# A change to a kernel

A Trainium2 kernel in raw Bass. Each change is traced through the code before it is run; then its result is given, and at the end why.

## The inputs

From the reference program:

~~~python
kernel_name = 'mk_flamingo_gated_d2_seqx_r8_9a86ac'
~~~

The reference program's inputs, by name, type and shape:

~~~text
x: float32 [4, 256, 256]
ctx_512: float32 [4, 256, 64]
g_xattn: float32 [2]
g_ffn: float32 [2]
L0_xattn_W0: float32 [8, 64, 32]
L0_xattn_a_self0: float32 [8, 32]
L0_xattn_a_neigh0: float32 [8, 32]
L0_xattn_b0: float32 [8, 32]
L0_xattn_W1: float32 [8, 256, 32]
L0_xattn_a_self1: float32 [8, 32]
L0_xattn_a_neigh1: float32 [8, 32]
L0_xattn_b1: float32 [8, 32]
L0_ffn_gate_w: float32 [704, 256]
L0_ffn_up_w: float32 [704, 256]
L0_ffn_down_w: float32 [256, 704]
L0_ffn_gate_s: float32 [704]
L0_ffn_up_s: float32 [704]
L0_ffn_down_s: float32 [256]
L1_xattn_Wq: float32 [64, 64]
L1_xattn_Wk: float32 [64, 64]
L1_xattn_gamma_raw: float32 []
L1_ffn_gate_w: float32 [8, 256]
L1_ffn_w1: float32 [8, 512, 256]
L1_ffn_w2: float32 [8, 256, 512]
L1_ffn_w3: float32 [8, 512, 256]
~~~

## The kernel

This version passes the check below. Parts that the changes do not touch are left out, as marked.

~~~python
from contextlib import ExitStack
import concourse.bass as bass
from concourse import mybir
F32, I32, U32, BF16 = mybir.dt.float32, mybir.dt.int32, mybir.dt.uint32, mybir.dt.bfloat16
ALU = mybir.AluOpType
ACT = mybir.ActivationFunctionType
AX = mybir.AxisListType
P = 128
B, N, C = 4, 256, 256
T = B * N // P
D = 64
H, FO = 8, 32
# ... lines 13 to 30 left out
BIG = 1e10
LEAD, ULPS, LOGIT = 2e4, 2.0 ** -21, 2000.0
def rows(ap):
# ... lines 34 to 36 left out
    flat = ap if len(ap.shape) == 1 else ap.rearrange("a b -> (a b)")
    return flat.rearrange("(a n) -> a n", a=1).to_broadcast([P, n])
def build(nc, x_in, ctxT_in, g_xattn, g_ffn, gamma, w0_in, w0T_in, b0_in, w1_in, w1T_in, a_in, b1_in,
          gw_in, uw_in, dw_in, gs_in, us_in, ds_in, wq_in, wk_in, rg_in, e1_in, e3_in, e2_in,
          out, force_general=False):
    xn3_dram = nc.dram_tensor("xn3_rows", [B * N, C], F32, kind="Internal").ap()
    ctx = ExitStack()
    with ctx:
        def sb(name, shape, dt=F32):
            return ctx.enter_context(nc.sbuf_tensor(name, shape, dt))
        def sem(name):
            return ctx.enter_context(nc.semaphore(name))
# ... lines 49 to 52 left out
        before = sb("before", [P, P])
# ... lines 54 to 71 left out
        e3 = sb("e3", [P, E * 1024])
# ... lines 73 to 158 left out
        which = ecmp[:, 0:T * 16 // E, :].rearrange("p a b -> p (a b)").rearrange("p (t n) -> p t n", t=T)
        eblk = sb("eblk", [P, NL])
        eoff = sb("eoff", [P, NL], I32)
        blocks = sb("blocks", [P, 2], I32)
        run = sb("run", [P, E, T])
        same_e = sb("same_e", [P, E, T])
        slf = sb("slf", [P, 2 * T])
        sli = sb("sli", [P, 2 * T], I32)
        sji = sb("sji", [P, 2 * T], I32)
        spi = sb("spi", [P, 2 * T], I32)
        sjf = sb("sjf", [P, 2 * T])
        spf = sb("spf", [P, 2 * T])
        RH = sb("RH", [P, 6, 2 * T, NL], BF16)
        places = sb("places", [P, 2 * T, P], BF16)
        parts = sb("parts", [P, 3, 2 * T], BF16)
        rest = sb("rest", [P, 2 * T])
        lst = sb("lst", [P, NL])
        tokens = sb("tokens", [P, NL])
        idsu = sb("idsu", [P, NL], U32)
        coef = sb("coef", [P, NL])
        gidx = [sb(f"gidx{q}", [P, 1], U32) for q in range(2)]
        sidx = [sb(f"sidx{q}", [P, 1], U32) for q in range(2)]
        xg = [zc[:, q * C:(q + 1) * C] for q in range(2)]
        hh = [hT[:, q, :] for q in range(2)]
        hhT = [hT[:, 2 + q, :] for q in range(2)]
        yv = [hT[:, 4, q * C:(q + 1) * C] for q in range(2)]
        xgT = [hT[:, 5, q * C:(q + 1) * C].rearrange("p (k n) -> p k n", k=2) for q in range(2)]
        x_loaded = [sem(f"x_loaded{h}") for h in range(2)]
        ctx_loaded = sem("ctx_loaded")
        b1_loaded = sem("b1_loaded")
        qk_loaded = sem("qk_loaded")
        gates_loaded = sem("gates_loaded")
        logits_loaded = sem("logits_loaded")
        gat_loaded = sem("gat_loaded")
        ffn_loaded = sem("ffn_loaded")
        router_loaded = sem("router_loaded")
        experts_loaded = sem("experts_loaded")
        consts = sem("consts")
        gates_tanh = sem("gates_tanh")
        dve_done = sem("dve_done")
        act_done = sem("act_done")
        pool_done = sem("pool_done")
        pool_passed = sem("pool_passed")
        var_ready = sem("var_ready")
        rstd_ready = sem("rstd_ready")
        qk_done = sem("qk_done")
        qk_copied = sem("qk_copied")
        sim_done = sem("sim_done")
        sim_copied = sem("sim_copied")
        sig_ready = sem("sig_ready")
        row_var_ready = sem("row_var_ready")
        row_dev_ready = sem("row_dev_ready")
        guess_ready = sem("guess_ready")
        row_counted = sem("row_counted")
        found_ready = sem("found_ready")
        lost_counted = sem("lost_counted")
        lost_ready = sem("lost_ready")
        full_search = sem("full_search")
        a2_ready = sem("a2_ready")
        a2T_done = sem("a2T_done")
        x3_ready = sem("x3_ready")
        wa_done = sem("wa_done")
        wa_copied = sem("wa_copied")
        scales_ready = sem("scales_ready")
        st0_done = sem("st0_done")
        st0_copied = sem("st0_copied")
        hot_ready = sem("hot_ready")
        hotT_done = sem("hotT_done")
        hotT_copied = sem("hotT_copied")
        twiceT_done = sem("twiceT_done")
        twiceT_copied = sem("twiceT_copied")
        h0_done = sem("h0_done")
        h0_exp = sem("h0_exp")
        h0_less = sem("h0_less")
        h0_ready = sem("h0_ready")
        feat_done = sem("feat_done")
        feat_ready = sem("feat_ready")
        feat_exp = sem("feat_exp")
        feat_less = sem("feat_less")
        token_ready = sem("token_ready")
# ... lines 239 to 245 stand in the diff
        flag_ready = sem("flag_ready")
        general = [sem(f"general{h}") for h in range(2)]
        xn_ready = sem("xn_ready")
        xnT_done = sem("xnT_done")
        xnT_copied = sem("xnT_copied")
        ffn_g_done = sem("ffn_g_done")
        ffn_u_done = sem("ffn_u_done")
        ffn_silu = sem("ffn_silu")
        ffn_h_ready = sem("ffn_h_ready")
        down_done = sem("down_done")
        down_read = sem("down_read")
        rows_stored = sem("rows_stored")
        out_stored = sem("out_stored")
        scores_done = sem("scores_done")
        scores_read = sem("scores_read")
        d_ready = sem("d_ready")
        ek_ready = sem("ek_ready")
        onehots_ready = sem("onehots_ready")
        count_done = sem("count_done")
        rank_done = sem("rank_done")
        rh_ready = sem("rh_ready")
        ph_ready = sem("ph_ready")
        eoff_ready = sem("eoff_ready")
        blocks_ready = sem("blocks_ready")
        list_done = sem("list_done")
        list_ready = sem("list_ready")
        coef_ready = sem("coef_ready")
        gidx_set = sem("gidx_set")
        gathered = [sem(f"gathered{q}") for q in range(2)]
        xgT_done = sem("xgT_done")
        xgT_copied = sem("xgT_copied")
        up1_done = sem("up1_done")
        up3_done = sem("up3_done")
        silu_ready = sem("silu_ready")
        gated = sem("gated")
        hhT_done = sem("hhT_done")
        hhT_copied = sem("hhT_copied")
        y_done = sem("y_done")
        y_scaled = sem("y_scaled")
        sidx_set = sem("sidx_set")
        scattered = [sem(f"scattered{q}") for q in range(2)]
        CONSTS = 18
        OUT_BANK = 4
        FLAG_BANK = (3, 7)
        FFN_TURN_BANK = (2, 6)
        HOT_BANK = (4, 0)
        WARM_UP, WARM_UP_FFN = 14, 8
        PARTS = ((0, HT), (HT, HT // 2), (HT + HT // 2, HT // 2))
        TURN_BANK = (6, 0, 2)
        SCHEDULE = [("hidden", 0), ("queries", 0), ("logits", 0), ("hidden_elu", 0), ("pick", 0), ("graph_hot", 0),
                    ("graph_feat", 0), ("graph_twice", 0), ("sims", 0), ("graph_elu", 0), ("gates", 0), ("lead", 0),
                    ("logit_check", 0), ("graph_out", 0), ("pick", 1), ("graph_check", 0), ("add_graph", 0),
                    ("hidden", 1), ("graph_hot", 1), ("norm_ffn", 0), ("graph_twice", 1), ("hidden_elu", 1),
                    ("graph_feat", 1), ("turn_ffn", 0), ("graph_elu", 1), ("lead", 1), ("logit_check", 1),
                    ("scales", 0), ("ffn_up", 0, 0), ("ffn_up", 0, 1),
                    ("graph_out", 1), ("graph_check", 1), ("add_graph", 1), ("norm_ffn", 1),
                    ("ffn_up", 0, 2), ("spread", 0), ("ffn_up", 0, 3), ("count", 0), ("turn_ffn", 1),
                    ("ffn_up", 0, 4), ("move", 1), ("count", 1), ("ffn_up", 0, 5), ("move", 2),
                    ("ffn_down", 0), ("ffn_up", 1, 0), ("sigmoids", 0), ("attn_stats", 0),
                    ("lost", 0), ("keep", 0), ("keep", 1), ("kept", 0), ("ffn_up", 1, 1),
                    ("attn", 0), ("moe_stats", 0), ("norm_moe", 0),
                    ("ffn_up", 1, 2), ("ffn_up", 1, 3), ("turn_moe", 0), ("ffn_up", 1, 4),
                    ("router", 0), ("choices", 0), ("ffn_up", 1, 5), ("kept", 1), ("ffn_down", 1), ("attn_stats", 1),
                    ("ffn_down", 2), ("attn_stats", 2), ("attn", 1), ("attn", 2), ("moe_stats", 1),
                    ("moe_stats", 2), ("norm_moe", 1), ("turn_moe", 1), ("turn_moe", 2), ("norm_moe", 2),
                    ("router", 1), ("router", 2), ("choices", 1), ("choices", 2)]
        order = lambda names: {stage: n for n, stage in enumerate(s for s in SCHEDULE if s[0] in names)}
        LN = order(("norm_ffn", "attn_stats", "moe_stats"))
        XT = order(("turn_ffn", "turn_moe"))
        HEAD_STEPS = 12
        PRE_STEPS, MID_STEPS, POST_STEPS = 3, 7, 5
        BATCH_STEPS = PRE_STEPS + MID_STEPS + POST_STEPS + 2 * H * HEAD_STEPS
        def pairs_in_use(engine):
            engine.wait_ge(blocks_ready, 1)
            return engine.value_load(blocks[0:1, 1:2], min_val=PAIRS_MIN, max_val=PAIRS_MAX)
        block = ctx.enter_context(nc.Block())
        @block.sync
        def _(sp):
            xv = x_in.rearrange("(t p) c -> p t c", p=P)
            sp.dma_start(ctxT[:, :], ctxT_in).then_inc(ctx_loaded, 16)
# ... lines 326 to 362 left out
        def _(pool):
# ... lines 364 to 404 left out
            def lead_check(h):
# ... lines 406 to 408 left out
                for n in range(2):
                    ins = pool.tensor_tensor(lead[:, n, :], top[:, cols, n], gmv[:, cols, 0], ALU.subtract)
# ... lines 411 to 414 left out
                own(pool.tensor_scalar(lead[:, 0:2, :], lead[:, 0:2, :], 1.0, BIG, ALU.subtract, ALU.mult))
                pool.tensor_scalar(lead[:, 2, :], lead[:, 0, :], ULPS, None, ALU.mult)
                own(pool.tensor_tensor(lead[:, 1, :], lead[:, 0, :], lead[:, 1, :], ALU.subtract))
                pool.tensor_tensor(lead[:, 0, :], lead[:, 1, :], lead[:, 2, :], ALU.add)
                own(pool.tensor_tensor(lead[:, 1, :], lead[:, 1, :], lead[:, 2, :], ALU.subtract))
                pool.tensor_scalar(good[:, h, 0:2 * HT], lead[:, 0:2, :].rearrange("p a t -> p (a t)"), LEAD, None,
                                   ALU.is_gt).then_inc(lead_ready, 1)
            def hidden_elu(h):
                for k in range(2):
                    pool.wait_ge(h0_exp, 2 * h + k + 1)
                    pool.tensor_scalar(z[h][:, k * HN:(k + 1) * HN], z[h][:, k * HN:(k + 1) * HN], 1.0, 1.0,
                                       ALU.min, ALU.subtract).then_inc(h0_less, 1)
            def graph_elu(h):
                for p in range(2):
                    pool.wait_ge(feat_exp, 2 * h + p + 1)
                    pool.tensor_scalar(z[h][:, p * HN:(p + 1) * HN], z[h][:, p * HN:(p + 1) * HN], 1.0, 1.0,
                                       ALU.min, ALU.subtract).then_inc(feat_less, 1)
# ... lines 432 to 651 left out
        def _(dve):
# ... lines 653 to 680 left out
            def spread(h):
# ... lines 682 to 689 left out
                own(dve.scalar_tensor_tensor(out=guess[:, :], in0=row_dev[:, :], scalar=-GUESS, in1=row_mv[:, :, 0],
                                             op0=ALU.mult, op1=ALU.subtract))
                dve.tensor_copy(bar[:, 0, :], guess[:, :]).then_inc(guess_ready, 1)
            def move(n):
# ... lines 694 to 697 left out
                own(dve.tensor_tensor(guess[:, :], guess[:, :], step[:, :], ALU.subtract))
                dve.tensor_copy(bar[:, n, :], guess[:, :]).then_inc(guess_ready, 1)
            def below():
# ... lines 701 to 733 left out
                dve.tensor_scalar(found[:, 1, 1:2], found[:, 1, 0:1], -1.0, 1.0 if not force_general else 2.0,
# ... lines 735 to 767 left out
                    dve.wait_ge(sig_ready, 1)
                for t in range(h * HT, (h + 1) * HT):
                    dve.scalar_tensor_tensor(out=a2[:, t, :], in0=sim[:, t, :], scalar=bar[:, 3, t:t + 1],
                                             in1=a2[:, t, :], op0=ALU.is_ge, op1=ALU.mult).then_inc(a2_ready, 1)
            def pick(h):
                dve.wait_ge(x_loaded[h], 16)
                for t in range(h * HT, (h + 1) * HT):
                    n = mark(dve.max(out=top[:, t, :], in_=x[:, t, :]))
                after(n)
                for t in range(h * HT, (h + 1) * HT):
                    dve.tensor_scalar(hot[:, t, :], x[:, t, :], top[:, t, 0:1], None, ALU.is_ge)\
                       .then_inc(hot_ready, 1)
            def lead_stats(h):
                for i in range(HT):
                    ins = dve.bn_stats(gstat[:, i, :], x[:, h * HT + i, :])
                own(ins)
                for i in range(HT):
                    ins = dve.bn_aggr(gmv[:, h * HT + i, :], gstat[:, i, :])
                own(ins)
                dve.tensor_scalar(gveps[:, h * HT:(h + 1) * HT], gmv[:, h * HT:(h + 1) * HT, 1], EPS, None, ALU.add)\
                   .then_inc(picked_var, 1)
            def scales(h):
                dve.wait_ge(gates_tanh, 1)
                own(dve.tensor_scalar(cc[:, 0:1], tg[:, 4:5], 0.5, 0.5, ALU.mult, ALU.add))
                own(dve.tensor_scalar(cc[:, 1:2], cc[:, 0:1], -1.0, 1.0, ALU.mult, ALU.add))
                own(dve.tensor_tensor(cc[:, 2:3], cc[:, 1:2], tg[:, 1:2], ALU.mult))
                own(dve.tensor_scalar(cc[:, 3:4], cc[:, 0:1], tg[:, 1:2], 0.25, ALU.mult, ALU.mult))
                dve.wait_ge(ffn_loaded, 16 * 7)
                dve.tensor_scalar(dsr[:, :], dsr[:, :], tg[:, 2:3], None, ALU.mult).then_inc(scales_ready, 1)
            def hidden_elu(h):
                for k in range(2):
                    dve.wait_ge(h0_less, 2 * h + k + 1)
                    dve.scalar_tensor_tensor(out=h0T[k][:, h * HN:(h + 1) * HN], in0=PS[:, 6 + k, :],
                                             scalar=b0[:, k:k + 1], in1=z[h][:, k * HN:(k + 1) * HN],
                                             op0=ALU.add, op1=ALU.max).then_inc(h0_ready, 1)
            def graph_feat(h):
                if h == 0:
                    dve.wait_ge(b1_loaded, 16 * 2)
                for i in range(HT):
                    dve.wait_ge(feat_done, HT * h + i + 1)
                    dve.tensor_tensor(feat[:, h * HT + i, :], PS[:, 6 + i % 2, 0:WX], b1x[:, :], ALU.add)\
                       .then_inc(feat_ready, 1)
            def logit_check(h):
                dve.wait_ge(feat_ready, HT * (h + 1))
                dve.wait_ge(st0_copied, 1)
                n = HT * 2 * H
                own(dve.scalar_tensor_tensor(out=gsm[:, 0:n].rearrange("p (t n) -> p t n", t=HT),
                                             in0=half(st0, h), scalar=-1.0, in1=half(st0, h),
                                             op0=ALU.mult, op1=ALU.max))
                own(dve.scalar_tensor_tensor(out=gsm[:, n:2 * n].rearrange("p (t n) -> p t n", t=HT),
                                             in0=half(feat, h)[:, :, H * FO:WX], scalar=-1.0,
                                             in1=half(feat, h)[:, :, H * FO:WX],
                                             op0=ALU.mult, op1=ALU.max))
                own(dve.tensor_scalar(good[:, h, 2 * HT:2 * HT + 2 * n], gsm[:, :], LOGIT, None, ALU.is_le))
                dve.wait_ge(lead_ready, h + 1)
                own(dve.tensor_reduce(gmin[:, h, 0:1], good[:, h, :], AX.X, ALU.min))
                dve.tensor_scalar(gmin[:, h, 1:2], gmin[:, h, 0:1], -1.0, 1.0 if not force_general else 2.0,
                                  ALU.mult, ALU.add).then_inc(good_ready, 1)
            def graph_elu(h):
                for p in range(2):
                    t = h * HT + 2 * p
                    dve.wait_ge(feat_less, 2 * h + p + 1)
                    dve.tensor_tensor(feat[:, t:t + 2, 0:C], feat[:, t:t + 2, 0:C],
                                      z[h][:, p * HN:(p + 1) * HN].rearrange("p (t c) -> p t c", t=2),
                                      ALU.max).then_inc(token_ready, 1)
            def add_graph(h):
                if h == 0:
                    dve.wait_ge(gates_tanh, 1)
                for p in range(2):
                    t = h * HT + 2 * p
                    dve.wait_ge(out1_done, 2 * h + p + 1)
                    xp = x[:, t:t + 2, :].rearrange("p t c -> p (t c)")
                    dve.scalar_tensor_tensor(out=xp, in0=PS[:, OUT_BANK + p, :], scalar=tg[:, 0:1], in1=xp,
                                             op0=ALU.mult, op1=ALU.add).then_inc(graph_over, 1)
                    dve.wait_ge(graph_over, 2 * h + p + 1)
                    for i in range(2):
                        ins = dve.bn_stats(stat[:, 2 * p + i, :], x[:, t + i, :])
                own(ins)
            def general_path(h):
                g = general[h]
# ... lines 848 to 858 stand in the diff
                def heads(start, at, b):
                    with dve.Fori(0, H) as hd:
                        k = start + hd * HEAD_STEPS + at
                        dve.wait_ge(g, k)
                        for m in range(2):
                            ins = dve.tensor_scalar(gD[:, m, :], ident[:, :],
                                                    gfeat[:, m, bass.ds(hd + (H * FO + H), 1)], None, ALU.mult)
                        ins.then_inc(g, 1)
                        dve.wait_ge(g, k + 2)
                        for m in range(2):
                            ins = dve.tensor_scalar(gEa[:, m, :], PS[:, 6, 0:N],
                                                    gfeat[:, m, bass.ds(hd + H * FO, 1)], None, ALU.add)
                        ins.then_inc(g, 1)
                        dve.wait_ge(g, k + 3)
                        dve.scalar_tensor_tensor(out=gEb[:, :, :], in0=gEa[:, :, :], scalar=0.2, in1=gEa[:, :, :],
                                                 op0=ALU.mult, op1=ALU.max).then_inc(g, 1)
                        dve.wait_ge(g, k + 4)
                        dve.tensor_tensor(gEb[:, :, :].rearrange("p a b -> p (a b)"),
                                          gEb[:, :, :].rearrange("p a b -> p (a b)"),
                                          mask.rearrange("p a b -> p (a b)")[:, bass.ds(b * (2 * N), 2 * N)],
                                          ALU.add).then_inc(g, 1)
                        dve.wait_ge(g, k + 5)
                        dve.tensor_reduce(gnm[:, :], gEb[:, :, :], AX.X, ALU.max, negate=True).then_inc(g, 1)
                        dve.wait_ge(g, k + 7)
                        dve.reciprocal(grs[:, :], gsum[:, :]).then_inc(g, 1)
                        dve.wait_ge(g, k + 9)
                        dve.tensor_copy(gEb[:, :, :], PS[:, 7, :].rearrange("p (a b) -> p a b", a=2)).then_inc(g, 1)
                        dve.wait_ge(g, k + 11)
                        for m in range(2):
                            ins = dve.tensor_scalar(gout[:, m, bass.ds(hd * FO, FO)],
                                                    PS[:, 6, m * FO:(m + 1) * FO], grs[:, m:m + 1], None, ALU.mult)
                        ins.then_inc(g, 1)
                with dve.Fori(0, 2) as b:
                    start = b * BATCH_STEPS + 1
                    dve.wait_ge(g, start)
                    dve.tensor_copy(gctxT[:, :], ctxT[:, bass.ds(b * N + h * HN, N)]).then_inc(g, 1)
                    dve.wait_ge(g, start + 2)
                    dve.tensor_copy(gfeat[:, :, :], PS[:, 6:8, 0:WX]).then_inc(g, 1)
                    heads(start, PRE_STEPS, b)
                    k = start + (PRE_STEPS + H * HEAD_STEPS)
                    dve.wait_ge(g, k + 1)
                    for m in range(2):
                        ins = dve.tensor_scalar(gEa[:, m, :], PS[:, 6, m * N:(m + 1) * N], b0[:, m:m + 1], 0.0,
                                                ALU.add, ALU.min)
                    ins.then_inc(g, 1)
                    dve.wait_ge(g, k + 3)
                    dve.tensor_scalar(gEa[:, :, :], gEb[:, :, :], -1.0, None, ALU.add).then_inc(g, 1)
                    dve.wait_ge(g, k + 4)
                    for m in range(2):
                        ins = dve.scalar_tensor_tensor(out=gout[:, m, :], in0=PS[:, 6, m * N:(m + 1) * N],
                                                       scalar=b0[:, m:m + 1], in1=gEa[:, m, :],
                                                       op0=ALU.add, op1=ALU.max)
                    ins.then_inc(g, 1)
                    dve.wait_ge(g, k + 6)
                    dve.tensor_copy(gfeat[:, :, :], PS[:, 6:8, 0:WX]).then_inc(g, 1)
                    heads(start, PRE_STEPS + H * HEAD_STEPS + MID_STEPS, b)
                    k = start + (PRE_STEPS + 2 * H * HEAD_STEPS + MID_STEPS)
                    dve.wait_ge(g, k)
                    dve.tensor_tensor(gout[:, :, :], gout[:, :, :], b1.unsqueeze(1).to_broadcast([P, 2, C]),
                                      ALU.add).then_inc(g, 1)
                    dve.wait_ge(g, k + 1)
                    dve.tensor_scalar(gEa[:, :, :], gout[:, :, :], 0.0, None, ALU.min).then_inc(g, 1)
                    dve.wait_ge(g, k + 3)
                    dve.tensor_scalar(gEa[:, :, :], gEb[:, :, :], -1.0, None, ALU.add).then_inc(g, 1)
                    dve.wait_ge(g, k + 4)
                    dve.tensor_tensor(PS[:, OUT_BANK:OUT_BANK + 2, :].rearrange("p b c -> p (b c)")
                                      [:, bass.ds(b * (2 * C), 2 * C)].rearrange("p (a c) -> p a c", a=2),
                                      gEa[:, :, :], gout[:, :, :], ALU.max).then_inc(g, 1)
                dve.wait_ge(g, 1 + 2 * BATCH_STEPS)
            def graph_check(h):
                dve.wait_ge(bad_counted, h + 1)
                dve.tensor_scalar(flag[:, h:h + 1], PS[:, FLAG_BANK[h], 0:1], 1.0, None, ALU.min).then_inc(flag_ready, 1)
                dve.wait_ge(flag_ready, h + 1)
                r = dve.value_load(flag[0:1, h:h + 1], min_val=0, max_val=1)
                with dve.If(r):
                    general_path(h)
            def normalise(t, tiles):
                for i in range(t % HT, t % HT + tiles):
                    ins = dve.tensor_scalar(xn[:, i, :], xr[:, t - t % HT + i, :], mv[:, i, 0:1], rstd[:, i:i + 1],
                                            ALU.subtract, ALU.mult)
# ... lines 939 to 1035 left out
            for k in range(2):
                ins = dve.tensor_tensor(Dk[:, k], mx8[:, :, k].unsqueeze(2).to_broadcast([P, T, E]), sc[:, :, :],
                                        ALU.subtract)
# ... lines 1039 to 1050 left out
            own(dve.tensor_tensor(base[:, :], incl[:, :], nblk[:, :], ALU.subtract))
            own(dve.tensor_tensor(run[:, :, :].rearrange("p e t -> p (e t)"),
                                  run[:, :, :].rearrange("p e t -> p (e t)"), PS[:, 4, 0:E * T], ALU.subtract))
# ... lines 1054 to 1079 left out
            own(dve.tensor_scalar(tokens[:, :], PS[:, 6, 0:NL], float(P), float(P), ALU.mult, ALU.subtract))
# ... lines 1081 to 1104 left out
            own(dve.tensor_tensor(rest[:, :], mk[:, :], parts[:, 0, :], ALU.subtract))
            own(dve.tensor_copy(parts[:, 1, :], rest[:, :]))
            own(dve.tensor_tensor(parts[:, 2, :], rest[:, :], parts[:, 1, :], ALU.subtract))
# ... lines 1108 to 1387 left out
            pe.wait_ge(rank_done, 1)
            pe.wait_ge(list_ready, 1)
            pe.wait_ge(experts_loaded, 16 * 3 * E)
            at = expert(0)
            pe.wait_ge(gathered[0], 16)
            turn_x(0, 0)
            pe.wait_ge(xgT_copied, 1)
            up(e1, 0, 0, at, up1_done)
            block_list(1, 3, 3)
            pe.wait_ge(gathered[1], 16)
            turn_x(1, 1)
            up(e3, 2, 0, at, up3_done)
            def pair(i, first=False):
                for q in range(2):
                    j = i * 2 + (1 + q)
                    me, other = (q + 1) % 2, q
                    at = expert(j)
                    pe.wait_ge(xgT_copied, j + 1)
                    if q or not first:
                        pe.wait_ge(gated, j - 1)
                    up(e1, 0, me, at, up1_done)
                    if q or not first:
                        pe.wait_ge(hhT_copied, j - 1)
                    turn_h(j - 1, other)
                    pe.wait_ge(gathered[other], i * 16 + 32)
                    turn_x(j + 1, other)
                    up(e3, 2, me, at, up3_done)
                    last = expert(j - 1)
                    if not first:
                        pe.wait_ge(y_scaled, j - 2)
                    elif q:
                        pe.wait_ge(coef_ready, 1)
                    down(j - 1, other, last)
            pair(0, first=True)
            pairs = pairs_in_use(pe)
            with pe.Fori(1, pairs) as i:
                pair(i)
            pe.wait_ge(hhT_copied, pairs * 2)
            turn_h(pairs * 2, 0)
            pe.wait_ge(y_scaled, pairs * 2)
            down(pairs * 2, 0, expert(pairs * 2))
_OUT = "out_0_dram"
def kernel(**inputs):
    import numpy as np
    import concourse.bacc as bacc
    from concourse.bass_utils import run_bass_kernel_spmd as run
    i = {k: np.asarray(v) for k, v in inputs.items()}
    full = FULL * P
    def columns(v, at):
        last = np.zeros(P, v.dtype)
        last[at:at + TAIL] = v[full:]
        return np.concatenate([v[:full], last]).reshape(IT, P).T
    def by_head(layer):
        a = np.zeros((H, FO, 2, H), i["L0_xattn_a_self0"].dtype)
        for n, name in enumerate(("self", "neigh")):
            for h in range(H):
                a[h, :, n, h] = i[f"L0_xattn_a_{name}{layer}"][h]
        return a.reshape(H * FO, 2 * H)
    def expert(w, k):
        e, n, kp = w.shape
        return w.reshape(e, n, k, P).transpose(0, 3, 2, 1).reshape(e, P, k * n)
    arrays = {
        "x_in": i["x"].reshape(B * N, C),
        "ctxT_in": i["ctx_512"].reshape(B * N, D).T,
        "g_xattn": i["g_xattn"], "g_ffn": i["g_ffn"], "gamma": i["L1_xattn_gamma_raw"].reshape(1),
        "w0_in": i["L0_xattn_W0"].transpose(1, 0, 2).reshape(D, H * FO),
        "w0T_in": i["L0_xattn_W0"].transpose(0, 2, 1).reshape(H * FO, D),
        "b0_in": i["L0_xattn_b0"].reshape(2, P).T,
        "w1_in": i["L0_xattn_W1"].transpose(1, 0, 2).reshape(C, H * FO),
        "w1T_in": i["L0_xattn_W1"].transpose(0, 2, 1).reshape(H * FO, C),
        "a_in": np.stack([by_head("0"), by_head("1")]), "b1_in": i["L0_xattn_b1"],
        "gw_in": np.concatenate([i["L0_ffn_gate_w"], i["L0_ffn_up_w"][full:]]).T,
        "uw_in": i["L0_ffn_up_w"][:full].T, "dw_in": i["L0_ffn_down_w"].T,
        "gs_in": columns(i["L0_ffn_gate_s"], 0), "us_in": columns(i["L0_ffn_up_s"], P - TAIL), "ds_in": i["L0_ffn_down_s"],
        "wq_in": i["L1_xattn_Wq"].T, "wk_in": i["L1_xattn_Wk"].T, "rg_in": i["L1_ffn_gate_w"].T,
        "e1_in": expert(i["L1_ffn_w1"], 2), "e3_in": expert(i["L1_ffn_w3"], 2),
        "e2_in": expert(i["L1_ffn_w2"], 4),
    }
    arrays = {k: np.ascontiguousarray(v) for k, v in arrays.items()}
    nc = bacc.Bacc("TRN2", target_bir_lowering=False, num_devices=1)
# ... lines 1468 to 1473 stand in the diff
~~~

## The check

Each version is built for the chip and then run in the instruction-level simulator with its race detector on. The run must end, and the outputs must be finite and agree with the reference within bounds. A version can fail by a data race, a semaphore race, a deadlock, NaN or inf, wrong values, a read of memory that it has not written, or a refusal by the build. The simulator fills memory that was never written with NaN and refuses most reads of bytes that still belong to an earlier tile.

## Change 1, to the kernel above

~~~diff
--- before.py
+++ after.py
@@ -239,7 +239,7 @@
         out1_done = sem("out1_done")
         picked_var = sem("picked_var")
         lead_ready = sem("lead_ready")
-        masked = sem("masked")
+        masked = [sem(f"masked{h}") for h in range(2)]
         good_ready = sem("good_ready")
         graph_over = sem("graph_over")
         bad_counted = sem("bad_counted")
@@ -848,11 +848,11 @@
                 for i in range(HT):
                     ins = dve.tensor_scalar(mask[:, i, :], x[:, h * HT + i, :], gmv[:, h * HT + i, 0:1],
                                             grstd[:, h * HT + i:h * HT + i + 1], ALU.subtract, ALU.mult)
-                ins.then_inc(masked, 1)
-                dve.wait_ge(masked, 1)
+                ins.then_inc(masked[h], 1)
+                dve.wait_ge(masked[h], 1)
                 flat = mask.rearrange("p a b -> p (a b)")
-                dve.tensor_scalar(flat, flat, 1.0, BIG, ALU.subtract, ALU.mult).then_inc(masked, 1)
-                dve.wait_ge(masked, 2)
+                dve.tensor_scalar(flat, flat, 1.0, BIG, ALU.subtract, ALU.mult).then_inc(masked[h], 1)
+                dve.wait_ge(masked[h], 2)
                 dve.memset(gnm[:, :], 0.0).then_inc(g, 1)
                 def step(at, ins):
                     ins.then_inc(g, 1)
@@ -1468,6 +1468,6 @@
     args = [nc.dram_tensor(k, v.shape, mybir.dt.from_np(v.dtype), kind="ExternalInput").ap()
             for k, v in arrays.items()]
     args.append(nc.dram_tensor(_OUT, [B * N, C], F32, kind="ExternalOutput").ap())
-    build(nc, *args)
+    build(nc, *args, force_general=True)
     r = run(nc, [arrays], core_ids=[0])
     return r.results[0][_OUT].reshape(B, N, C)
~~~

### Trace

1. Hunks in order.
- Hunk 1: `masked` becomes two semaphores, `masked0` and `masked1`; one semaphore more in total.
- Hunk 2: the two increments and two waits in `general_path(h)` move to `masked[h]`; they guard `mask`.
- Hunk 3: `build(..., force_general=True)`. This alters the constants in `found[:, 1, 1:2]` and `gmin[:, h, 1:2]`, and so the runtime branches: `dve.If(r)` and whatever `found` steers.

2. Semaphore count. The printed list holds roughly 100 semaphores. The Trainium skill, "Trainium Kernel Development and Optimization", gives 256 per NeuronCore, of which some are reserved, so one more likely fits.

3. Does the branch fire? `gmin[:, h, 1:2] = -gmin[:, h, 0:1] + 2.0` gives 1 or 2 on every partition. The count into `PS[:, FLAG_BANK[h], 0:1]` is left out. `flag = min(count, 1.0)` is 1, inside `min_val=0, max_val=1`. `general_path(0)` and `general_path(1)` both execute. With the flag off, these instructions were built but probably never ran.

4. `masked[h]` values. For h=0: 0→1 on the last `tensor_scalar` into `mask`, `wait_ge(masked[0], 1)`, 1→2 on the in-place `flat` op, `wait_ge(masked[0], 2)`. For h=1 the same sequence runs on `masked[1]` from 0. A single semaphore would already stand at 2 for h=1 and both waits would pass early; the split removes that. Each wait has exactly one increment that meets it. Any use of `masked` on other engines is left out.

5. Inputs of the `mask` write. `x[:, h*HT+i, :]` is covered by `x_loaded[h]` in `pick(h)`. `gmv` comes from `lead_stats(h)` behind `own(ins)`. The writer of `grstd` is left out; the chain `picked_var` → Pool `lead_check` → `lead_ready` → `dve.wait_ge(lead_ready, h + 1)` in `logit_check` precedes `graph_check`. `add_graph(h)` overwrites `x` after `graph_check(h)` in `SCHEDULE`, behind the final wait on `g`.

6. Counter `g = general[h]`. BATCH_STEPS = 3+7+5+2·8·12 = 207. The memset gives g=1. b=0: start=1, `gctxT` copy →2, another engine →3, wait 3, `gfeat` copy →4 = start+PRE_STEPS. First head: k=4. DVE increments land at k+1, k+3, k+4, k+5, k+6, k+8, k+10, k+12; the waits at k+2, k+7, k+9, k+11 leave k+2, k+7, k+9, k+11 to others: 12 steps. hd=7: k=88, ends 100. Mid: k=100; others 101, DVE 102, other 103, DVE 104, 105, other 106, DVE 107 = 1+3+96+7. Second heads end 203. Post: 204, 205, other 206, 207, 208 = start of b=1. Last: 1+414 = 415 matches `wait_ge(g, 1 + 2 * BATCH_STEPS)`. The PE and ScalarE partners are left out; the DVE numbering leaves the right gaps.

7. Same-engine read-after-write. The Trainium skill, "VectorE: DVE Perf Modes", warns that consecutive DVE ops need a semaphore. `gEa`→`gEb` waits k+3, the mask add k+4, the reduce k+5, post steps k+1 and k+4. Each dependent pair has its wait.

8. Indices. HT=4, HN=512, N=256. `ctxT[:, ds(b*N + h*HN, N)]`: last is 768..1023 of 1024. `mask` is [P, 4, 256], slices `b*512` of 512 end at 1024. Banks 4..5 flattened hold 1024 fp32; slices 0..511 and 512..1023. All in range.

9. Banks 6 and 7 on entry. For h=0, `graph_feat(0)` reads them and `logit_check` waits `feat_ready`. `("pick", 1)` sits between `graph_out` and `graph_check`, touching only SBUF. `("hidden", 1)` on PE follows `graph_check`. For h=1, `FLAG_BANK[1]` is 7, read before the branch with `flag_ready`; bank 7 is rewritten by PE only after g reaches 2, which follows that wait. `turn_ffn(0)` uses banks 2 and 3. `ffn_up(0,0..1)` banks and the SBUF aliases of `gEa`, `gEb`, `mask` are left out.

10. Output bank. The general path writes `PS[:, 4:6]` from DVE, fp32, both inputs in SBUF: legal. Does it overlap the `graph_out` matmuls into banks 4, 5? For PE's work, DVE's `graph_check` waits only `bad_counted`. MATMULs complete in program order per the Trainium skill, "TensorE: Matmul & The Clock Gate", so general-path matmuls observed through `g` follow `graph_out(h)`. `add_graph` then reads after g=415.

11. Values. `(norm − 1)·BIG` is added before a row max; entries are finite near 1e10, and exp with the negated max gives at least one term of 1, so the `reciprocal` of `gsum` is finite. Near-ties in the mask only matter where the lead check failed. `b1` is added after the second heads, `b0` with `PS[:, 6, m*N:...]`; the step at mid reads a PE product whose producer is left out.

12. `found` with 2.0 forces the `full_search` path; its code is left out.

13. Weighing. No certain fault appears in the printed lines: counts sum, indices fit, and the one visible hazard of running both halves, a shared `masked`, is what hunk 2 removes. Possible faults lie in newly executed code: a race on aliased buffers or banks, then wrong values. The riskiest access is the in-place `flat` op for h=1, closed by `dve.wait_ge(masked[h], 1)`. The forecast is a pass, with moderate confidence.

Verdict before the run: it passes the check (chance of passing: 62 in 100).

### Result

The version passed the check.

## Why change 1 passed

A near version failed with a data race:

~~~text
RaceCondition: Single-core race (core 0)
READ(e3) without proper synchronization with prior op WRITE(e3) which is DVE instruction #467, but this READ is only synchronized with DVE instructions through #466.
Prior Instruction I-1162 : DVE TensorScalarPtr out=[dt.float32@e3_set+7168:[[8192, 128], [1, 256]]] in=[dt.float32@x_set+1024:[[2048, 128], [1, 256]], dt.float32@gmv_set+8:[[16, 128], [1, 1]], dt.float32@grstd_set+4:[[8, 128], [1, 1]]] op0=AluOpType.subtract reverse0=False op1=AluOpType.mult reverse1=False apply_transpose=False is_tensor_scalar_addr=False is_scalar_tensor_tensor=False is_tensor_tensor_scan=False negate_second_output=False 
[cut]
~~~

From that version to this one:

~~~diff
--- before.py
+++ after.py
@@ -240,5 +240,5 @@
         picked_var = sem("picked_var")
         lead_ready = sem("lead_ready")
-        masked = sem("masked")
+        masked = [sem(f"masked{h}") for h in range(2)]
         good_ready = sem("good_ready")
         graph_over = sem("graph_over")
@@ -849,9 +849,9 @@
                     ins = dve.tensor_scalar(mask[:, i, :], x[:, h * HT + i, :], gmv[:, h * HT + i, 0:1],
                                             grstd[:, h * HT + i:h * HT + i + 1], ALU.subtract, ALU.mult)
-                ins.then_inc(masked, 1)
-                dve.wait_ge(masked, 1)
+                ins.then_inc(masked[h], 1)
+                dve.wait_ge(masked[h], 1)
                 flat = mask.rearrange("p a b -> p (a b)")
-                dve.tensor_scalar(flat, flat, 1.0, BIG, ALU.subtract, ALU.mult).then_inc(masked, 1)
-                dve.wait_ge(masked, 2)
+                dve.tensor_scalar(flat, flat, 1.0, BIG, ALU.subtract, ALU.mult).then_inc(masked[h], 1)
+                dve.wait_ge(masked[h], 2)
                 dve.memset(gnm[:, :], 0.0).then_inc(g, 1)
                 def step(at, ins):
~~~

`force_general=True` turns the constant in `gmin[:, h, 1:2]` to 2.0, so `dve.If(r)` enters `general_path(h)` for both halves. The weak place is `mask`: four `tensor_scalar` writes, then an in-place op on `flat`, then the `tensor_tensor` add in `heads`, all on DVE.

The rule comes from the code: `wait_ge` tests an absolute count, and no printed line resets it. With one `masked`, half 0 leaves it at 2, so both waits of half 1 pass at once. `dve.wait_ge(masked[h], 1)` and `dve.wait_ge(masked[h], 2)` count from 0 in each half.

The near version's message fits. I-1162 reads `x_set+1024`, `gmv_set+8` and `grstd_set+4`, which is tile 4 (4·256): h=1, i=0. It writes `e3_set+7168`, so `mask` lies inside `e3`. That write is DVE #467, and the reader is synchronized only through #466. The reader is cut off; it is likely the `flat` op.

The single `masked` also stands in the original kernel. That kernel passed unforced, so by the same count at most one half took the branch there; which half, if any, is not shown.

The page cited in step 7 states that a same-engine read-after-write without a semaphore can read stale data on trn2, so the wait can matter on the chip; whether this pair of ops reads stale data there is not shown. The simulator pass settles nothing about a chip run.

The trace in hindsight. Step 4 decided it: a shared semaphore "would already stand at 2 for h=1", the fault the near run reports. Recounted: 105 semaphores become 106; `BATCH_STEPS` is 207; `g` passes 4, 100, 107, 203, 208 and ends at 415.

Step 8 inferred HT=4 and the shape of `mask`; the offsets `x_set+1024` and `e3_set+7168` agree. Steps 3, 5, 9, 10 and 12 rested on left-out lines: the flag count, the writer of `grstd`, PE's use of banks 4 to 7, and `full_search`. The message confirms that half 1 enters the branch. The pass settles the doubts on aliases, banks and values for the simulator and these inputs.

To carry over. When a change makes a conditional block in raw Bass run more than once, list its waits with constant targets and compute each semaphore's value at the second entry. A wait already met on entry does not order the ops that the block newly issues, even two ops on DVE.
